# A change to a kernel

A Trainium2 kernel in Tile. Each change is traced through the code before it is run; then its result is given, and at the end why.

## The inputs

From the reference program:

~~~python
kernel_name = 'mk_xattn_ffn_d2_seqx_r4_5add20'
~~~

The reference program's inputs, by name, type and shape:

~~~text
x: float32 [4, 512, 256]
ctx_1024: float32 [4, 512, 256]
L0_xattn_W_diff: float32 [256, 256]
L0_xattn_b_diff: float32 [256]
L0_xattn_ln_g: float32 [256]
L0_xattn_ln_b: float32 [256]
L0_xattn_W1: float32 [1024, 256]
L0_xattn_b1: float32 [1024]
L0_xattn_W2: float32 [256, 1024]
L0_xattn_b2: float32 [256]
L0_ffn_W_in: float32 [256, 256]
L0_ffn_b_in: float32 [256]
L0_ffn_W_gate: float32 [256, 8]
L0_ffn_b_gate: float32 [8]
L0_ffn_W1: float32 [8, 256, 1024]
L0_ffn_b1: float32 [8, 1024]
L0_ffn_W2: float32 [8, 1024, 256]
L0_ffn_b2: float32 [8, 256]
L0_ffn_W_out: float32 [256, 256]
L0_ffn_b_out: float32 [256]
L1_xattn_Wq: float32 [256, 256]
L1_xattn_bq: float32 [256]
L1_xattn_Wk: float32 [256, 256]
L1_xattn_bk: float32 [256]
L1_xattn_Wv: float32 [256, 256]
L1_xattn_bv: float32 [256]
L1_xattn_Wo: float32 [256, 256]
L1_xattn_bo: float32 [256]
L1_ffn_w_red: float32 [256, 16]
L1_ffn_wg: float32 [8, 16]
L1_ffn_W1: float32 [8, 256, 512]
L1_ffn_b1: float32 [8, 512]
L1_ffn_W2: float32 [8, 512, 256]
L1_ffn_b2: float32 [8, 256]
~~~

## The kernel

This version passes the check below. Parts that the changes do not touch are left out, as marked.

~~~python
from contextlib import ExitStack
from itertools import chain
import numpy as np
import concourse.bacc as bacc
import concourse.bass as bass
import concourse.tile as tile
from concourse import mybir
from concourse._compat import with_exitstack
from concourse.bass import ts
from concourse.bass_utils import run_bass_kernel_spmd
from concourse.masks import make_identity
F32 = mybir.dt.float32
AF = mybir.ActivationFunctionType
ALU = mybir.AluOpType
AX = mybir.AxisListType
I32 = mybir.dt.int32
B, S, D = 4, 512, 256
P = 128
NT = S // P
NC = D // P
HD = 1024
NE = 8
H1 = 512
HEADS, DH = 16, 16
NG = 4
RED = 16
LN_EPS = 1e-5
P_EPS = 1e-8
N = B * S
CAP = N
ROW = D + 1
TT = 256
TILES0 = (2 * N + NE * (TT - 1)) // TT
TILES1 = (N + NE * (TT - 1)) // TT
NOWHERE = 1 << 20
@with_exitstack
def xattn_ffn_kernel(ctx: ExitStack, tc: tile.TileContext, a: dict, out: bass.AP):
    nc = tc.nc
    const = ctx.enter_context(tc.tile_pool(name="const", bufs=1))
    wpool = ctx.enter_context(tc.tile_pool(name="weights", bufs=2))
# ... lines 41 to 46 stand in the diff
    def load_batch(b):
        xb = const.tile([P, NT, D], F32, tag=f"x{b}", name=f"x{b}")
        cb = cpool.tile([P, NT, D + 2], F32, tag=f"c{b}", name=f"c{b}")
        nc.sync.dma_start(xb, a["x"][b].rearrange("(p t) d -> p t d", t=NT))
        nc.sync.dma_start(cb[:, :, 0:D], a["ctx_1024"][b].rearrange("(p t) d -> p t d", t=NT))
        nc.gpsimd.memset(cb[:, :, D : D + 2], 1.0)
        xs.append(xb)
        cs.append(cb)
    load_batch(0)
    ident = const.tile([P, P], F32, tag="ident", name="ident")
    make_identity(nc, ident)
    halved = const.tile([P, NT], F32, tag="halved", name="halved")
    nc.gpsimd.memset(halved, -0.5)
    falling = const.tile([P, NT, NE], F32, tag="falling", name="falling")
    for e in range(NE):
        nc.gpsimd.memset(falling[:, :, e : e + 1], float(NE - e))
    def rows(name, n=D):
        w = const.tile([P, NC, n], F32, tag=name, name=name)
        nc.sync.dma_start(w, a[name].rearrange("(c p) n -> p c n", p=P))
        return w
    def columns(name):
        w = const.tile(list(a[name].shape), F32, tag=name, name=name)
        nc.sync.dma_start(w, a[name])
        return w
    def spread_row(name, n=D):
        w = const.tile([P, n], F32, tag=name, name=name)
        nc.sync.dma_start(w, a[name].partition_broadcast(P))
        return w
    def packed(name):
        padded = wpool.tile([P, NC, HEADS, 32], F32, tag="w1", name=f"{name}_in")
        w = const.tile([P, NC, HEADS, DH], F32, tag=name, name=name)
        nc.sync.dma_start(padded, a[name].rearrange("(c p) (h r) -> p c h r", p=P, r=32))
        for c in range(NC):
            nc.gpsimd.tensor_copy(w[:, c, :, :], padded[:, c, :, 1 : 1 + DH])
        return w.rearrange("p c h d -> p c (h d)")
    def packed_column(name):
        w = const.tile([P, NC], F32, tag=name, name=name)
        for hd in range(HEADS):
            c, r = divmod(hd * DH, P)
            g, j = divmod(hd, 4)
            nc.sync.dma_start(w[r : r + DH, c : c + 1], a[name][32 * j + 1 : 32 * j + 1 + DH, g : g + 1])
        return w
    def load_w1(ap, n):
        w = wpool.tile([P, NC, n], F32, tag="w1", name="w1")
        nc.sync.dma_start(w, ap.rearrange("(c p) n -> p c n", p=P))
        return w
    def load_w2(ap, n):
# ... lines 94 to 119 stand in the diff
        before, before, pattern=[[1, P]], compare_op=ALU.is_gt, fill=0.0, base=0, channel_multiplier=-1
    )
    ones = const.tile([P, P], F32, tag="ones", name="ones")
    nc.gpsimd.memset(ones, 1.0)
    region = const.tile([P, NT, NE], F32, tag="region", name="region")
    full = const.tile([P, NE, CAP // TT], F32, tag="full", name="full")
    number = const.tile([P, TILES0, NE], F32, tag="number", name="number")
# ... lines 127 to 139 left out
    PIECES = 16
    def clear(layer):
        n = (NE + 1) * CAP // PIECES
        for i in range(PIECES):
            piece = nc.sync.dma_start(
                sent[layer][i * n : (i + 1) * n, :].rearrange("(p r) w -> p r w", p=P),
                nowhere.unsqueeze(1).to_broadcast([P, n // P, ROW]),
            )
            tc.keep_in_program_order(piece)
# ... lines 149 to 171 stand in the diff
            ps = psT.tile([P, S], F32, tag="psT", name="psTr")
            for t in range(NT):
                nc.tensor.transpose(ps[:, ts(t, P)], src[:, t, ts(c, P)], ident)
            if finish is not None:
                finish(dst[:, c, :], ps, c)
            elif c % 2:
# ... lines 178 to 274 stand in the diff
            more = small.tile([P, NE, CAP // TT], F32, tag="more", name="more")
            nc.vector.tensor_tensor(more, over(n, CAP // TT), full, ALU.is_gt)
            count = small.tile([P, NE], F32, tag="count", name="count")
            nc.vector.tensor_reduce(count, more, AX.X, ALU.add)
            end = small.tile([P, NE], F32, tag="end", name="end")
            nc.vector.tensor_tensor_scan(end, ones[:, 0:NE], count, 0.0, ALU.mult, ALU.add)
            past = small.tile([P, TILES0, NE], F32, tag="past", name="past")
            e = small.tile([P, TILES0], F32, tag="e_of", name="e_of")
# ... lines 283 to 301 left out
        def tiles(self, n_tiles, usual, n, w1_all, w2_all, b1_all, b2_all, func, tp, midp, pm_pool, po_pool, also):
            def load(i):
                e = nc.sync.value_load(self.expert[0:1, i : i + 1], min_val=0, max_val=NE - 1)
                row = nc.sync.value_load(self.row[0:1, i : i + 1], min_val=0, max_val=NE * CAP)
                rows = tp.tile([P, TT // P, ROW], F32, tag="rows", name="rows")
# ... lines 307 to 315 left out
                ps = psT.tile([P, NC, TT // P, P], F32, tag="psT", name="psIn")
# ... lines 317 to 322 left out
            def give(rows, w2, b2, mid):
                y = tp.tile([P, TT // P, D], F32, tag="y", name="y")
                def take(u, po):
                    nc.vector.tensor_tensor(y[:, u, :], po, b2, ALU.add)
                    i = nc.gpsimd.indirect_dma_start(
                        out=came[self.layer][:, :],
                        out_offset=bass.IndirectOffsetOnAxis(ap=rows[:, u, D:ROW].bitcast(I32), axis=0),
                        in_=y[:, u, :],
                        in_offset=None,
                        bounds_check=came[self.layer].shape[0] - 1,
                        oob_is_err=False,
# ... lines 334 to 337 left out
            def run(first, last):
                rows, w1, w2, b1, b2 = load(first)
                inT = turn(rows)
                for i in range(first, last):
                    mid = hidden(w1, n, inT, b1, func, midp, pm_pool)
                    now = rows, w2, b2, mid
                    if i + 1 < last:
                        rows, w1, w2, b1, b2 = load(i + 1)
# ... lines 346 to 351 left out
    def hidden(w1, n, inT, bias, func, midp, psum):
        m = inT.shape[2]
        mid = midp.tile([P, n // P, m], F32, tag="mid", name="mid")
        for k in range(n // P):
            pm = psum.tile([P, m], F32, tag="pm", name="pm")
            for c in range(NC):
                nc.tensor.matmul(pm, w1[:, c, ts(k, P)], inT[:, c, :], start=c == 0, stop=c == NC - 1)
            if func == AF.Relu and k % 2:
                nc.vector.tensor_scalar(mid[:, k, :], pm, bias[:, k : k + 1], 0.0, ALU.add, ALU.max)
            else:
                nc.scalar.activation(mid[:, k, :], pm, func, bias=bias[:, k : k + 1])
        return mid
    def project(mid, w2, psum, use):
        n = mid.shape[1]
        for t in range(mid.shape[2] // P):
            po = psum.tile([P, D], F32, tag="po", name="po")
# ... lines 368 to 385 stand in the diff
    def negated(dst, ps, c):
        if c % 2:
            nc.scalar.mul(dst, ps, -1.0)
        else:
            nc.vector.tensor_scalar(dst, ps, -1.0, None, ALU.mult)
    def affine(dst, ps, c):
        nc.vector.tensor_scalar(dst, ps, ln_g_col[:, c : c + 1], ln_b_col[:, c : c + 1], ALU.mult, ALU.add)
    with tc.tile_pool(name="l0a", bufs=2) as lp, tc.tile_pool(name="l0tmp", bufs=2) as tp, tc.tile_pool(
        name="l0mid", bufs=1
# ... lines 395 to 423 stand in the diff
                pm = pm_pool.tile([P, S], F32, tag="pm", name="pm_sid")
                for c in range(NC):
                    nc.tensor.matmul(pm, lT[:, c, ts(m, P)], dT[:, c, :], start=c == 0, stop=c == NC - 1)
                nc.scalar.activation(es[:, m, :], pm, AF.Exp, scale=-1.0 / D**0.5)
                yield
            neg = tp.tile([P, NT, D], F32, tag="neg", name="neg", bufs=1)
            for t in range(NT):
                pf = po_pool.tile([P, D + 2], F32, tag="po", name="pf")
# ... lines 432 to 439 left out
            diffT = lp.tile([P, NC, S], F32, tag="lT", name="diffT")
# ... lines 441 to 443 left out
            for t in range(NT):
                pd = po_pool.tile([P, D], F32, tag="po", name="pd")
                for c in range(NC):
                    nc.tensor.matmul(pd, diffT[:, c, ts(t, P)], wdT[:, c, :], start=c == 0, stop=c == NC - 1)
                nc.vector.tensor_tensor(f[:, t, :], pd, q[:, t, :], ALU.add)
                yield
        def perceive(b):
            xb, f = xs[b], fs[b]
# ... lines 452 to 457 stand in the diff
            yield
            mid = midp.tile([P, HD // P, S], F32, tag="mid", name="mid")
            for k in range(HD // P):
                pm = pm_pool.tile([P, S], F32, tag="pm", name="pm")
                for c in range(NC):
# ... lines 463 to 468 stand in the diff
                    nc.tensor.matmul(
                        po, mid[:, k, ts(t, P)], w2_mlp[:, k, :], start=k == 0, stop=k == HD // P - 1
                    )
# ... lines 472 to 482 stand in the diff
            vc = wpool.tile([P, NT, D], F32, tag="w2", name="vc")
            cT, kc = kc[:, 0, :, :], kc[:, 1, :, :]
            for c in range(NC):
                ps = psT.tile([P, S], F32, tag="psT", name="psTr1")
                for t in range(NT):
                    nc.tensor.transpose(ps[:, ts(t, P)], cb[:, t, ts(c, P)], ident)
                nc.scalar.copy(cT[:, c, :], ps)
                yield
            for m in range(NC):
                ps = psT.tile([P, S], F32, tag="psT", name="pk")
                for c in range(NC):
                    nc.tensor.matmul(ps, wk[:, c, ts(m, P)], cT[:, c, :], start=c == 0, stop=c == NC - 1)
                nc.scalar.activation(kc[:, m, :], ps, AF.Identity, bias=bk[:, m : m + 1])
                yield
            nc.sync.dma_start(keys[b].rearrange("(m p) s -> p m s", p=P), kc)
            for t in range(0, NT, 2):
                pv = psT.tile([P, 2, D], F32, tag="psT", name="pv")
                for u in range(2):
                    for c in range(NC):
                        nc.tensor.matmul(
                            pv[:, u, :], cT[:, c, ts(t + u, P)], wv[:, c, :], start=c == 0, stop=c == NC - 1
                        )
                    yield
                nc.vector.tensor_tensor(
                    vc[:, t : t + 2, :], pv, bv.unsqueeze(1).to_broadcast([P, 2, D]), ALU.add
# ... lines 508 to 525 stand in the diff
    def places(pool):
        i = len(kTs)
        kT = pool.tile([P, NG, S], F32, tag=f"kT{i}", name=f"kT{i}")
        qT = pool.tile([P, NG, S], F32, tag=f"qT{i}", name=f"qT{i}")
        va = pool.tile([P, NT, HEADS, 32], F32, tag=f"va{i}", name=f"va{i}")
        kTs.append(kT)
        qTs.append(qT)
        vas.append(va)
# ... lines 534 to 540 left out
    def fetch(b):
        kT, va = kTs[b % 2], vas[b % 2]
        for hd in range(HEADS):
            g, r = divmod(hd, 4)
            tc.keep_in_program_order(
                nc.sync.dma_start(kT[32 * r + 1 : 32 * r + 1 + DH, g, :], keys[b][hd * DH : (hd + 1) * DH, :])
            )
            if r == 3:
                yield
        vc = heads.tile([P, NT, HEADS, DH], F32, tag="vc", name="vc1")
        tc.keep_in_program_order(nc.sync.dma_start(vc.rearrange("p t h d -> p (t h d)"), values[b]))
        yield
# ... lines 553 to 603 stand in the diff
            tp, midp, pm_pool, po_pool, early,
        )
        back = came[0].rearrange("(k b p t) d -> k b p t d", k=2, b=B, t=NT)
        for b in range(B):
            y1 = tp.tile([P, NT, D], F32, tag="xn", name="y1")
            y2 = tp.tile([P, NT, D], F32, tag="tT", name="y2")
            nc.sync.dma_start(y1, back[0, b])
            nc.sync.dma_start(y2, back[1, b])
            for t in range(NT):
                nc.vector.tensor_scalar(y1[:, t, :], y1[:, t, :], shares[b][:, 0, t : t + 1], None, ALU.mult)
                nc.vector.scalar_tensor_tensor(
                    y1[:, t, :], y2[:, t, :], shares[b][:, 1, t : t + 1], y1[:, t, :], ALU.mult, ALU.add
                )
            aT = xtp.tile([P, NC, S], F32, tag="xnT", name="aT")
            transposed(aT, y1)
            def add_x(t, po, xb=xs[b]):
                nc.vector.tensor_tensor(xb[:, t, :], po, xb[:, t, :], ALU.add)
# ... lines 621 to 627 stand in the diff
    ) as ps_pool:
        AHEAD = 2
# ... lines 630 to 639 stand in the diff
                for t in range(NT):
                    nc.tensor.transpose(ps[:, ts(t, P)], src[:, t, ts(c, P)], ident)
                nc.scalar.copy(dst[:, c, :], ps)
                yield
        def prepare(b):
            xb = xs[b]
            xn = sp.tile([P, NT, D], F32, tag="xn", name="xn1")
            xnT = xtp.tile([P, NC, S], F32, tag="xnT", name="xnT1")
# ... lines 648 to 652 left out
            for m in range(NC):
                ps = psT.tile([P, S], F32, tag="psT", name="pq")
# ... lines 655 to 658 left out
        def place(b):
# ... lines 660 to 665 left out
            for hd in range(HEADS):
                g, r = divmod(hd, 4)
                m, at = divmod(hd * DH, P)
# ... lines 669 to 698 left out
            pt = psT.tile([P, S], F32, tag="psT", name="pt")
# ... lines 700 to 712 left out
        def divide(i, avs):
            b, g = divmod(i, NG)
            if g == 0:
                ctxs[b] = lp.tile([P, NT, HEADS, DH], F32, tag="ctx", name="ctx")
            ps = psT.tile([P, NT, 4, 32], F32, tag="psT", name="psCtx")
# ... lines 718 to 727 left out
        def finish(b):
            xb = xs[b]
            cxT = xtp.tile([P, NC, S], F32, tag="xnT", name="cxT")
            yield from flipped(cxT, ctxs[b].rearrange("p t h d -> p t (h d)"), "psTr2")
            for t in range(0, NT, 2):
                po = psT.tile([P, 2, D], F32, tag="psT", name="po1")
                for u in range(2):
                    for c in range(NC):
                        nc.tensor.matmul(
                            po[:, u, :], cxT[:, c, ts(t + u, P)], wo[:, c, :], start=c == 0, stop=c == NC - 1
                        )
# ... lines 739 to 781 stand in the diff
            nc.gpsimd.memset(nms[i], 0.0)
        side = []
        exs = {}
        def step():
            while side and next(side[0], "end") == "end":
                side.pop(0)
        with tc.manual_schedule(engines={mybir.EngineType.PE}):
# ... lines 789 to 794 left out
            for i in range(-AHEAD, groups + 1):
                if (i + AHEAD) % NG == 0 and (i + AHEAD) // NG + 1 < B:
                    side.append(prepare((i + AHEAD) // NG + 1))
                for n in range(2 * NT):
# ... lines 799 to 807 left out
                            av = psT.tile([P, S], F32, tag="psT", name="av")
                        weigh(i, t, av)
                    if n == 0 and i >= 0 and i % NG == 0 and i // NG + 1 < B:
                        place(i // NG + 1)
                    if n == 1 and 0 <= i + 1 < groups:
                        put_greatest(i + 1)
                    elif n == 3 and i > 0:
                        divide(i - 1, avs)
                        if i % NG == 0:
# ... lines 817 to 824 stand in the diff
        name="f1mid", bufs=2
# ... lines 826 to 832 stand in the diff
        )
        back = came[1].rearrange("(b p t) d -> b p t d", b=B, t=NT)
        for b in range(B):
            y1 = tp.tile([P, NT, D], F32, tag="y1", name="y1")
            nc.sync.dma_start(y1, back[b])
# ... lines 838 to 885 left out
~~~

## The check

Each version is built for the chip and then run in the instruction-level simulator with its race detector on. The run must end, and the outputs must be finite and agree with the reference within bounds. A version can fail by a data race, a semaphore race, a deadlock, NaN or inf, wrong values, a read of memory that it has not written, or a refusal by the build. The simulator fills memory that was never written with NaN and refuses most reads of bytes that still belong to an earlier tile. Tile gives a tile its slot at its first write; tiles of one tag take their slots in the order in which the code first writes them, while other ready work may be reordered; a deadlock over slots is found when the kernel is built. The race detector takes semaphore waits and drains, with what follows from them, as order. Queue order serves between TensorE's matmuls and transposes, except in the row-tile case below; on another engine it does not order a compute instruction's write after an earlier compute instruction's read, whatever the distance. It also counts as data races, when nothing orders them, two engines on one PSUM bank and 32-partition quadrant, reads included; two matmuls from different row tiles of one tiling mode into one bank and quadrant; and two Pool instructions in which different Q7 cores both read or both write the same 16 partitions, the cores being counted from each operand's start partition. A wait on an engine's compute instruction covers its earlier compute instructions. Most reads of SBUF or PSUM bytes last written under another tensor's name are refused, padding included.

## Change 1, to the kernel above

~~~diff
--- before.py
+++ after.py
@@ -41,6 +41,7 @@
     small = ctx.enter_context(tc.tile_pool(name="small", bufs=3))
     xtp = ctx.enter_context(tc.tile_pool(name="xnT", bufs=2))
     psT = ctx.enter_context(tc.tile_pool(name="psT", bufs=2, space=bass.MemoryType.PSUM))
+    fp0 = ctx.enter_context(tc.tile_pool(name="f0", bufs=1))
     layer0 = ExitStack()
     cpool = layer0.enter_context(tc.tile_pool(name="context", bufs=1))
     xs, cs = [], []
@@ -94,26 +95,31 @@
         w = wpool.tile([P, n // P, D], F32, tag="w2", name="w2")
         nc.sync.dma_start(w, ap.rearrange("(k p) n -> p k n", p=P))
         return w
+    wk, wv = packed("Wk_pad"), rows("L1_xattn_Wv")
+    bk, bv = packed_column("bk_pad"), spread_row("L1_xattn_bv")
+    load_batch(1)
     wdT = rows("WdT")
     b_diff = spread_row("L0_xattn_b_diff")
-    load_batch(1)
     ln_g_col, ln_b_col = columns("ln_g_col"), columns("ln_b_col")
     w1_mlp, b1_mlp = load_w1(a["W1T"], HD), columns("b1_mlp_col")
     b2_mlp, w2_mlp = spread_row("L0_xattn_b2"), load_w2(a["W2T"], HD)
     ln_g, ln_b = spread_row("L0_xattn_ln_g"), spread_row("L0_xattn_ln_b")
-    wk, wv = packed("Wk_pad"), rows("L1_xattn_Wv")
-    bk, bv = packed_column("bk_pad"), spread_row("L1_xattn_bv")
+    w_in = const.tile([P, NC, D + NE], F32, tag="w_in", name="w_in")
+    nc.sync.dma_start(w_in[:, :, 0:D], a["L0_ffn_W_in"].rearrange("(c p) n -> p c n", p=P))
+    w_gate, b_in = rows("L0_ffn_W_gate", NE), columns("b_in_col")
+    b_gate = spread_row("L0_ffn_b_gate", NE)
     load_batch(2)
     load_batch(3)
-    w_in, w_gate, w_out = rows("L0_ffn_W_in"), rows("L0_ffn_W_gate", NE), rows("L0_ffn_W_out")
-    b_in, b_gate, b_out = columns("b_in_col"), spread_row("L0_ffn_b_gate", NE), spread_row("L0_ffn_b_out")
-    wq, bo = packed("Wq_pad"), spread_row("L1_xattn_bo")
-    bq = packed_column("bq_pad")
-    wo = const.tile([P, NC, D], F32, tag="wo", name="wo")
-    for hd in range(HEADS):
-        c, r = divmod(hd * DH, P)
-        nc.sync.dma_start(wo[r : r + DH, c, :], a["Wo_pad"][32 * hd + 1 : 32 * hd + 1 + DH, :])
-    w_red, wg = rows("L1_ffn_w_red", RED), columns("L1_ffn_wg")
+    def load_later():
+        w_out, b_out = rows("L0_ffn_W_out"), spread_row("L0_ffn_b_out")
+        wq, bo = packed("Wq_pad"), spread_row("L1_xattn_bo")
+        bq = packed_column("bq_pad")
+        wo = const.tile([P, NC, D], F32, tag="wo", name="wo")
+        for hd in range(HEADS):
+            c, r = divmod(hd * DH, P)
+            nc.sync.dma_start(wo[r : r + DH, c, :], a["Wo_pad"][32 * hd + 1 : 32 * hd + 1 + DH, :])
+        w_red, wg = rows("L1_ffn_w_red", RED), columns("L1_ffn_wg")
+        return w_out, b_out, wq, bo, bq, wo, w_red, wg
     before = const.tile([P, P], F32, tag="before", name="before")
     nc.gpsimd.memset(before, 1.0)
     nc.gpsimd.affine_select(
@@ -149,23 +155,27 @@
             yield
     keys = [tc.dram_tile([D, S], F32, name=f"keys{b}") for b in range(B)]
     values = [tc.dram_tile([P, NT * D], F32, name=f"values{b}") for b in range(B)]
+    def pad(n):
+        for _ in range(n):
+            yield
     def over(v, n):
         return v.unsqueeze(2).to_broadcast([P, v.shape[1], n])
-    def per_token(v):
-        return v.unsqueeze(1).to_broadcast([P, NT, v.shape[1]])
-    def normalize(dst, src, engine=None):
+    def per_token(v, n=NT):
+        return v.unsqueeze(1).to_broadcast([P, n, v.shape[1]])
+    def normalize(dst, src, engine=None, tts=range(NT)):
         stats = small.tile([P, NT, nc.vector.BN_STATS_DIM], F32, tag="stats", name="stats")
         mv = small.tile([P, NT, nc.vector.BN_AGGR_DIM], F32, tag="mv", name="mv")
         var = small.tile([P, NT], F32, tag="var", name="var")
         rstd = small.tile([P, NT], F32, tag="rstd", name="rstd")
-        for t in range(NT):
+        these = slice(tts[0], tts[-1] + 1)
+        for t in tts:
             nc.vector.bn_stats(stats[:, t, :], src[:, t, 0:D])
             nc.vector.bn_aggr(mv[:, t, :], stats[:, t, :])
-        nc.vector.tensor_scalar(var, mv[:, :, 1], LN_EPS, None, ALU.add)
-        nc.gpsimd.tensor_tensor(rstd, var, halved, ALU.pow)
-        for t in range(NT):
+        nc.vector.tensor_scalar(var[:, these], mv[:, these, 1], LN_EPS, None, ALU.add)
+        nc.gpsimd.tensor_tensor(rstd[:, these], var[:, these], halved[:, these], ALU.pow)
+        for t in tts:
             (engine or nc.vector).tensor_scalar(
-                dst[:, t, :], src[:, t, 0:D], mv[:, t, 0:1], rstd[:, t : t + 1], ALU.subtract, ALU.mult
+                dst[:, t, 0:D], src[:, t, 0:D], mv[:, t, 0:1], rstd[:, t : t + 1], ALU.subtract, ALU.mult
             )
     def transposed(dst, src, finish=None):
         for c in range(NC):
@@ -178,97 +188,71 @@
                 nc.scalar.copy(dst[:, c, :], ps)
             else:
                 nc.vector.tensor_copy(dst[:, c, :], ps)
-    def softmax(p, lg):
-        m = small.tile([P, NT], F32, tag="sm_m", name="sm_m")
-        z = small.tile([P, NT, NE], F32, tag="sm_z", name="sm_z")
+    def first_max(lg, ones, k):
+        n = lg.shape[1]
+        m = small.tile([P, n], F32, tag=f"fm_m{k}", name=f"fm_m{k}")
+        key = small.tile([P, n, NE], F32, tag=f"fm_k{k}", name=f"fm_k{k}")
+        top = small.tile([P, n], F32, tag=f"fm_t{k}", name=f"fm_t{k}")
         nc.vector.tensor_reduce(m, lg, AX.X, ALU.max)
-        nc.vector.tensor_tensor(z, lg, over(m, NE), ALU.subtract)
-        nc.scalar.activation(z, z, AF.Exp)
-        s = small.tile([P, NT], F32, tag="sm_s", name="sm_s")
-        r = small.tile([P, NT], F32, tag="sm_r", name="sm_r")
-        nc.vector.tensor_reduce(s, z, AX.X, ALU.add)
-        nc.vector.reciprocal(r, s)
-        nc.vector.tensor_tensor(p, z, over(r, NE), ALU.mult)
-    def first_max(p, which):
-        m = small.tile([P, NT], F32, tag=f"fm_m{which}", name=f"fm_m{which}")
-        key = small.tile([P, NT, NE], F32, tag=f"fm_k{which}", name=f"fm_k{which}")
-        top = small.tile([P, NT], F32, tag=f"fm_t{which}", name=f"fm_t{which}")
-        one = small.tile([P, NT, NE], F32, tag=f"fm_o{which}", name=f"fm_o{which}")
-        nc.vector.tensor_reduce(m, p, AX.X, ALU.max)
-        nc.vector.tensor_tensor(key, p, over(m, NE), ALU.is_equal)
-        nc.vector.tensor_tensor(key, key, falling, ALU.mult)
+        nc.vector.tensor_tensor(key, lg, over(m, NE), ALU.is_equal)
+        nc.vector.tensor_tensor(key, key, falling[:, 0:n, :], ALU.mult)
         nc.vector.tensor_reduce(top, key, AX.X, ALU.max)
-        nc.vector.tensor_tensor(one, key, over(top, NE), ALU.is_equal)
-        return m, one
+        nc.vector.tensor_tensor(ones[:, :, k, :], key, over(top, NE), ALU.is_equal)
+        return m
     class Dispatch:
-        def __init__(self, layer, pool, psum, tag):
+        def __init__(self, layer, pool):
             self.layer, self.pool, self.group = layer, pool, f"send{layer}"
-            self.psum, self.tag = psum, tag
             self.seen = pool.tile([P, NT + 1, NE], F32, tag="seen0", name="seen0")
             nc.vector.memset(self.seen[:, 0, :], 0.0)
-        def rows_of(self, b, T, picks, bufs=2):
-            rows = []
+        def rows_of(self, b, picks, pool):
+            self.rows = []
             for k in range(picks):
-                r = self.pool.tile([P, NT, ROW], F32, tag=f"rows{k}", name=f"rows{k}", bufs=bufs)
+                r = pool.tile([P, NT, ROW], F32, tag=f"rows{k}", name=f"rows{k}", bufs=1)
                 nc.gpsimd.iota(
                     r[:, :, D:ROW].bitcast(I32), pattern=[[1, NT], [0, 1]], base=k * N + b * S, channel_multiplier=NT
                 )
-                rows.append(r)
-            self.rows = rows
-            for half in range(2):
-                ps = psT.tile([P, 2, NC, P], F32, tag="psT", name="psRow")
-                for t in range(2):
-                    for c in range(NC):
-                        nc.tensor.transpose(ps[:, t, c, :], T[:, c, ts(2 * half + t, P)], ident)
-                for k, r in enumerate(rows):
-                    dst = r[:, 2 * half : 2 * half + 2, 0:D]
-                    src = ps.rearrange("p t c n -> p t (c n)")
-                    if k or picks == 1:
-                        nc.scalar.copy(dst, src)
-                    else:
-                        nc.vector.tensor_copy(dst, src)
-                yield
-        def send(self, b, ones_of):
+                self.rows.append(r)
+            return self.rows
+        def send(self, b, tts, chosen, psum, tag):
             pool, seen = self.pool, self.seen
-            for t in range(NT):
-                for k, one in enumerate(ones_of):
-                    nc.vector.tensor_tensor(seen[:, t + 1, :], seen[:, t + (k > 0), :], one[:, t, :], ALU.add)
-            both = ones_of[0]
-            if len(ones_of) == 2:
-                both = small.tile([P, NT, NE], F32, tag="both", name="both")
-                nc.vector.tensor_tensor(both, ones_of[0], ones_of[1], ALU.add)
-            rank = self.psum.tile([P, NT, NE], F32, tag=self.tag, name="rank")
+            n, picks = chosen.shape[1:3]
+            these = slice(tts[0], tts[-1] + 1)
+            both = chosen[:, :, 0, :]
+            if picks == 2:
+                both = small.tile([P, n, NE], F32, tag="both", name="both")
+                nc.vector.tensor_tensor(both, chosen[:, :, 0, :], chosen[:, :, 1, :], ALU.add)
+            for t in tts:
+                nc.vector.tensor_tensor(seen[:, t + 1, :], seen[:, t, :], both[:, t - tts[0], :], ALU.add)
+            rank = psum.tile([P, n, NE], F32, tag=tag, name="rank")
             nc.tensor.matmul(rank, before, both, start=True, stop=False)
-            nc.tensor.matmul(rank, ones, seen[:, 0:NT, :], start=False, stop=True)
-            place = small.tile([P, NT, NE], F32, tag="place", name="place")
-            nc.vector.tensor_tensor(place, rank, region, ALU.add)
-            slots = []
-            for k, one in enumerate(ones_of):
-                mine = small.tile([P, NT, NE], F32, tag=f"mine{k}", name=f"mine{k}")
-                at = small.tile([P, NT], F32, tag=f"at{k}", name=f"at{k}")
-                slot = pool.tile([P, NT], I32, tag=f"slot{k}", name=f"slot{k}", bufs=2)
-                nc.vector.tensor_tensor(mine, place, one, ALU.mult)
-                nc.vector.tensor_reduce(at, mine, AX.X, ALU.add)
-                nc.vector.tensor_copy(slot, at)
-                slots.append(slot)
-            for t in range(NT):
+            nc.tensor.matmul(rank, ones, seen[:, these, :], start=False, stop=True)
+            place = small.tile([P, n, NE], F32, tag="place", name="place")
+            mine = small.tile([P, n, picks, NE], F32, tag="mine", name="mine")
+            at = small.tile([P, n, picks], F32, tag="at", name="at")
+            slot = pool.tile([P, n, picks], I32, tag="slot", name="slot", bufs=2)
+            nc.vector.tensor_tensor(place, rank, region[:, 0:n, :], ALU.add)
+            nc.vector.tensor_tensor(
+                mine, chosen, place.unsqueeze(2).to_broadcast([P, n, picks, NE]), ALU.mult
+            )
+            nc.vector.tensor_reduce(at, mine, AX.X, ALU.add)
+            nc.vector.tensor_copy(slot, at)
+            for t in tts:
                 for k, r in enumerate(self.rows):
                     i = nc.gpsimd.indirect_dma_start(
                         out=sent[self.layer][:, :],
-                        out_offset=bass.IndirectOffsetOnAxis(ap=slots[k][:, t : t + 1], axis=0),
+                        out_offset=bass.IndirectOffsetOnAxis(ap=slot[:, t - tts[0], k : k + 1], axis=0),
                         in_=r[:, t, :],
                         in_offset=None,
-                        bounds_check=(NE + 1) * CAP - 1,
-                        oob_is_err=False,
                     )
                     tc.declare_no_dep(i.ins, group=self.group, reason="rows of their own")
                     tc.add_to_no_dep_group(self.group, i.ins)
-            nxt = pool.tile([P, NT + 1, NE], F32, tag=f"seen{(b + 1) % 2}", name=f"seen{b + 1}")
-            nc.vector.tensor_copy(nxt[:, 0, :], seen[:, NT, :])
-            self.seen = nxt
-        def plan(self, tiles):
+            if tts[-1] == NT - 1:
+                nxt = pool.tile([P, NT + 1, NE], F32, tag=f"seen{(b + 1) % 2}", name=f"seen{b + 1}")
+                nc.vector.tensor_copy(nxt[:, 0, :], seen[:, NT, :])
+                self.seen = nxt
+        def plan(self, psum, tag):
             pool = self.pool
-            pn = self.psum.tile([P, NE], F32, tag=self.tag, name="pn")
+            pn = psum.tile([P, NE], F32, tag=tag, name="pn")
             nc.tensor.matmul(pn, ones, self.seen[:, 0, :], start=True, stop=True)
             n = small.tile([P, NE], F32, tag="n", name="n")
             nc.vector.tensor_copy(n, pn)
@@ -368,18 +352,17 @@
             for k in range(n):
                 nc.tensor.matmul(po, mid[:, k, ts(t, P)], w2[:, k, :], start=k == 0, stop=k == n - 1)
             use(t, po)
-    def probabilities(p, log, src, pool):
-        th = pool.tile([P, NT, D], F32, tag="th", name="th")
+    def probabilities(p, log, src):
         s = small.tile([P, NT], F32, tag="pr_s", name="pr_s")
         r = small.tile([P, NT], F32, tag="pr_r", name="pr_r")
-        nc.scalar.activation(th, src, AF.Tanh)
+        nc.scalar.activation(p, src, AF.Tanh)
         yield
-        nc.vector.tensor_scalar(th, th, 0.499, 0.5, ALU.mult, ALU.add)
-        nc.vector.tensor_reduce(s, th, AX.X, ALU.add)
+        nc.vector.tensor_scalar(p, p, 0.499, 0.5, ALU.mult, ALU.add)
+        nc.vector.tensor_reduce(s, p, AX.X, ALU.add)
         nc.vector.tensor_scalar(s, s, P_EPS, None, ALU.add)
         nc.vector.reciprocal(r, s)
         for t in range(NT):
-            nc.vector.tensor_scalar(p[:, t, :], th[:, t, :], r[:, t : t + 1], P_EPS, ALU.mult, ALU.max)
+            nc.vector.tensor_scalar(p[:, t, :], p[:, t, :], r[:, t : t + 1], P_EPS, ALU.mult, ALU.max)
         yield
         nc.scalar.activation(log, p, AF.Ln)
         yield
@@ -395,29 +378,32 @@
     ) as midp, tc.tile_pool(
         name="l0p_m", bufs=3, space=bass.MemoryType.PSUM
     ) as pm_pool, tc.tile_pool(name="l0p_o", bufs=3, space=bass.MemoryType.PSUM) as po_pool:
-        fs = {}
-        def attend(b):
+        qs, ps_, logs, fs = {}, {}, {}, {}
+        def front(b):
             xb, cb = xs[b], cs[b]
-            q = lp.tile([P, NT, D], F32, tag="q", name=f"q{b}")
-            qp = tp.tile([P, NT, D], F32, tag="qp", name="qp")
-            ql = tp.tile([P, NT, D], F32, tag="ql", name="ql")
+            q = qs[b] = lp.tile([P, NT, D], F32, tag="q", name=f"q{b}")
+            qp = ps_[b] = tp.tile([P, NT, D], F32, tag="qp", name="qp")
+            ql = logs[b] = tp.tile([P, NT, D], F32, tag="ql", name="ql")
             kp = tp.tile([P, NT, D], F32, tag="kp", name="kp", bufs=1)
             kl = tp.tile([P, NT, D], F32, tag="kl", name="kl", bufs=1)
             normalize(q, xb)
             yield
-            of_q, of_k = probabilities(qp, ql, q, tp), probabilities(kp, kl, cb[:, :, 0:D], tp)
+            of_q, of_k = probabilities(qp, ql, q), probabilities(kp, kl, cb[:, :, 0:D])
             for _ in of_k:
                 next(of_q)
                 yield
-            nc.gpsimd.tensor_tensor(qp, qp, kp, ALU.subtract)
+            nc.vector.tensor_tensor(qp, qp, kp, ALU.subtract)
+            nc.gpsimd.tensor_tensor(q, q, per_token(b_diff), ALU.add)
+            yield
             nc.vector.tensor_tensor(ql, ql, kl, ALU.subtract)
-            nc.gpsimd.tensor_tensor(q, q, per_token(b_diff), ALU.add)
+            yield
+        def attend(b):
+            cb, q = cs[b], qs[b]
             dT = xtp.tile([P, NC, S], F32, tag="xnT", name="dT")
             lT = lp.tile([P, NC, S], F32, tag="lT", name="lT")
-            yield
-            transposed(dT, qp)
-            yield
-            transposed(lT, ql)
+            transposed(dT, ps_[b])
+            yield
+            transposed(lT, logs[b])
             yield
             es = lp.tile([P, NT, S], F32, tag="es", name="es", bufs=1)
             for m in range(NT):
@@ -452,6 +438,7 @@
             h = tp.tile([P, NT, D], F32, tag="h", name="h", bufs=1)
             normalize(h, f)
             nc.gpsimd.tensor_tensor(f, f, per_token(b2_mlp), ALU.add)
+            nc.gpsimd.tensor_tensor(xb, xb, per_token(ln_b), ALU.add)
             yield
             hT = xtp.tile([P, NC, S], F32, tag="xnT", name="hT")
             transposed(hT, h, affine)
@@ -463,6 +450,7 @@
                     nc.tensor.matmul(pm, w1_mlp[:, c, ts(k, P)], hT[:, c, :], start=c == 0, stop=c == NC - 1)
                 nc.scalar.activation(mid[:, k, :], pm, AF.Gelu, bias=b1_mlp[:, k : k + 1])
                 yield
+            o = tp.tile([P, NT, D], F32, tag="h", name="o", bufs=1)
             for t in range(NT):
                 po = po_pool.tile([P, D], F32, tag="po", name="po")
                 for k in range(HD // P):
@@ -472,11 +460,107 @@
                     if k % 4 == 3:
                         yield
                 nc.vector.tensor_tensor(f[:, t, :], po, f[:, t, :], ALU.add)
-            o = tp.tile([P, NT, D], F32, tag="h", name="o", bufs=1)
-            normalize(o, f)
-            nc.gpsimd.tensor_tensor(o, o, per_token(ln_g), ALU.mult)
-            nc.gpsimd.tensor_tensor(xb, xb, per_token(ln_b), ALU.add)
-            nc.gpsimd.tensor_tensor(xb, xb, o, ALU.add)
+                if t % 2:
+                    two = range(t - 1, t + 1)
+                    normalize(o, f, tts=two)
+                    for dst, x, y, op in (o, o, per_token(ln_g, 2), ALU.mult), (xb, xb, o, ALU.add):
+                        y = y[:, t - 1 : t + 1, :] if y is o else y
+                        nc.vector.tensor_tensor(dst[:, t - 1 : t + 1, :], x[:, t - 1 : t + 1, :], y, op)
+                    made.add((b, t // 2))
+        def gate_weights():
+            ps = psT.tile([P, NC, D], F32, tag="psT", name="psW")
+            for m in range(NC):
+                for c in range(NC):
+                    nc.tensor.transpose(ps[:, m, ts(c, P)], w_in[:, c, ts(m, P)], ident)
+            turned = xtp.tile([P, NC, D], F32, tag="xnT", name="turned")
+            nc.scalar.copy(turned, ps)
+            b_all = xtp.tile([P, NC, P], F32, tag="xnT", name="b_all")
+            nc.vector.tensor_copy(b_all, b_in.unsqueeze(2).to_broadcast([P, NC, P]))
+            yield
+            pg = psT.tile([P, NC, NE], F32, tag="psT", name="pw")
+            for c in range(NC):
+                for m in range(NC):
+                    nc.tensor.matmul(
+                        pg[:, c, :], turned[:, m, ts(c, P)], w_gate[:, m, :], start=m == 0, stop=m == NC - 1
+                    )
+            nc.vector.tensor_copy(w_in[:, :, D : D + NE], pg)
+            pb = psT.tile([P, D + NE], F32, tag="psT", name="pb")
+            for c in range(NC):
+                nc.tensor.matmul(pb[:, ts(c, P)], b_all[:, c, :], ident, start=True, stop=True)
+            for c in range(NC):
+                nc.tensor.matmul(pb[:, D : D + NE], b_all[:, c, :], w_gate[:, c, :], start=c == 0, stop=c == NC - 1)
+            nc.vector.tensor_copy(b_row, pb)
+            nc.vector.tensor_tensor(b_row[:, D : D + NE], b_row[:, D : D + NE], b_gate, ALU.add)
+            yield
+        def select_weights():
+            sq = small.tile([NE, RED], F32, tag="wg_sq", name="wg_sq")
+            nrm = small.tile([NE, 1], F32, tag="wg_n", name="wg_n")
+            nc.vector.tensor_tensor(sq, wg, wg, ALU.mult)
+            nc.vector.tensor_reduce(nrm, sq, AX.X, ALU.add)
+            nc.vector.tensor_scalar(nrm, nrm, 1e-8, None, ALU.max)
+            nc.gpsimd.tensor_tensor(nrm, nrm, halved[0:NE, 0:1], ALU.pow)
+            nc.vector.tensor_scalar(sq, wg, nrm, None, ALU.mult)
+            yield
+            pw = psT.tile([P, S], F32, tag="psT", name="pw")
+            nc.tensor.transpose(pw[0:RED, D : D + NE], sq, ident[0:NE, 0:NE])
+            for c in range(NC):
+                nc.tensor.transpose(pw[0:RED, ts(c, P)], w_red[:, c, :], ident)
+            turned = xtp.tile([P, NC, S], F32, tag="xnT", name="turned")
+            nc.vector.tensor_copy(turned[0:RED, 0, 0 : D + NE], pw[0:RED, 0 : D + NE])
+            yield
+            pg = psT.tile([P, NC, NE], F32, tag="psT", name="pw")
+            for c in range(NC):
+                nc.tensor.matmul(
+                    pg[:, c, :], turned[0:RED, 0, ts(c, P)], turned[0:RED, 0, D : D + NE], start=True, stop=True
+                )
+            nc.vector.tensor_copy(w_sel, pg)
+            yield
+        def choose(b, half):
+            while (b, half) not in made:
+                yield
+            xb, two = xs[b], range(2 * half, 2 * half + 2)
+            these = slice(2 * half, 2 * half + 2)
+            if half == 0:
+                xns[b] = tp.tile([P, NT, D], F32, tag="neg", name="xn", bufs=1)
+                send.rows_of(b, 2, tp)
+            xn, to = xns[b], list(send.rows)
+            normalize(xn, xb, tts=two)
+            yield
+            ps = psT.tile([P, NC, 2, P], F32, tag="psT", name="psGate")
+            for c in range(NC):
+                for u, t in enumerate(two):
+                    nc.tensor.transpose(ps[:, c, u, :], xn[:, t, ts(c, P)], ident)
+            xnT = tp.tile([P, NC, 2 * P], F32, tag="gT", name="gT", bufs=1)
+            nc.scalar.copy(xnT, ps.rearrange("p c u n -> p c (u n)"))
+            yield
+            lg = small.tile([P, 2, NE], F32, tag="lg", name="lg")
+            pts = []
+            for u, t in enumerate(two):
+                pt = po_pool.tile([P, D + NE], F32, tag="po", name="pt")
+                for c in range(NC):
+                    nc.tensor.matmul(pt, xnT[:, c, ts(u, P)], w_in[:, c, :], start=c == 0, stop=c == NC - 1)
+                nc.vector.tensor_tensor(lg[:, u, :], pt[:, D : D + NE], b_row[:, D : D + NE], ALU.add)
+                nc.vector.tensor_tensor(to[0][:, t, 0:D], pt[:, 0:D], b_row[:, 0:D], ALU.add)
+            nc.scalar.copy(to[1][:, these, 0:D], to[0][:, these, 0:D])
+            yield
+            chosen = small.tile([P, 2, 2, NE], F32, tag="chosen", name="chosen")
+            m1 = first_max(lg, chosen, 0)
+            rest = small.tile([P, 2, NE], F32, tag="rest", name="rest")
+            nc.vector.scalar_tensor_tensor(rest, chosen[:, :, 0, :], -1e30, lg, ALU.mult, ALU.add)
+            m2 = first_max(rest, chosen, 1)
+            yield
+            send.send(b, two, chosen, po_pool, "po")
+            nc.gpsimd.tensor_tensor(xb[:, these, :], xb[:, these, :], per_token(b_out, 2), ALU.add)
+            yield
+            if half == 0:
+                shares.append(fp0.tile([P, 2, NT], F32, tag=f"share{b}", name=f"share{b}"))
+            share = shares[b][:, :, these]
+            nc.vector.tensor_tensor(share[:, 1, :], m2, m1, ALU.subtract)
+            nc.scalar.activation(share[:, 1, :], share[:, 1, :], AF.Exp)
+            nc.vector.tensor_scalar(share[:, 0, :], share[:, 1, :], 1.0, None, ALU.add)
+            nc.vector.reciprocal(share[:, 0, :], share[:, 0, :])
+            nc.vector.tensor_tensor(share[:, 1, :], share[:, 1, :], share[:, 0, :], ALU.mult)
+            yield
         def remember(b):
             cb = cs[b]
             kc = wpool.tile([P, 2, NC, S], F32, tag="w1", name="kc")
@@ -508,18 +592,26 @@
                 )
                 yield
             nc.sync.dma_start(values[b], vc.rearrange("p t d -> p (t d)"))
-        def part(steps, n):
-            for _ in range(n):
-                next(steps, None)
-                yield
         def together(*steps):
             steps = [x for x in steps if x is not None]
             while steps:
                 steps = [x for x in steps if next(x, "end") != "end"]
+        made, xns, shares = set(), {}, []
+        send = Dispatch(0, fp0)
+        w_sel = fp0.tile([P, NC, NE], F32, tag="w_sel", name="w_sel")
+        b_row = fp0.tile([P, D + NE], F32, tag="b_row", name="b_row")
+        both = lambda b: chain(choose(b, 0), choose(b, 1))
         clear0 = clear(0)
-        together(attend(0))
-        for b in range(B):
-            together(perceive(b), attend(b + 1) if b + 1 < B else None, remember(b), part(clear0, PIECES // B))
+        together(front(0))
+        together(remember(0))
+        together(attend(0), remember(1), front(1))
+        w_out, b_out, wq, bo, bq, wo, w_red, wg = load_later()
+        together(gate_weights())
+        together(select_weights())
+        together(perceive(0), attend(1), front(2), clear0)
+        together(perceive(1), both(0), attend(2), front(3))
+        together(perceive(2), both(1), attend(3))
+        together(perceive(3), both(2), remember(2), both(3), remember(3))
     layer0.close()
     heads = ctx.enter_context(tc.tile_pool(name="heads", bufs=1))
     kTs, vas, qTs = [], [], []
@@ -553,51 +645,12 @@
         for t in range(NT):
             tc.keep_in_program_order(nc.gpsimd.tensor_copy(va[:, t, :, 1 : 1 + DH], vc[:, t, :, :]))
             yield
-    with tc.tile_pool(name="f0", bufs=1) as fp, tc.tile_pool(name="f0tmp", bufs=2) as tp, tc.tile_pool(
+    with tc.tile_pool(name="f0tmp", bufs=2) as tp, tc.tile_pool(
         name="f0mid", bufs=2
     ) as midp, tc.tile_pool(
         name="f0p_m", bufs=3, space=bass.MemoryType.PSUM
     ) as pm_pool, tc.tile_pool(name="f0p_o", bufs=3, space=bass.MemoryType.PSUM) as po_pool:
-        send = Dispatch(0, fp, po_pool, "po")
-        shares = []
-        for b in range(B):
-            xb = xs[b]
-            xn = tp.tile([P, NT, D], F32, tag="xn", name="xn")
-            normalize(xn, xb)
-            nc.gpsimd.tensor_tensor(xb, xb, per_token(b_out), ALU.add)
-            xnT = xtp.tile([P, NC, S], F32, tag="xnT", name="xnT")
-            transposed(xnT, xn)
-            tT = tp.tile([P, NC, S], F32, tag="tT", name=f"tT{b}")
-            for m in range(NC):
-                pm = pm_pool.tile([P, S], F32, tag="pm", name="pm_in")
-                for c in range(NC):
-                    nc.tensor.matmul(pm, w_in[:, c, ts(m, P)], xnT[:, c, :], start=c == 0, stop=c == NC - 1)
-                nc.vector.tensor_scalar(tT[:, m, :], pm, b_in[:, m : m + 1], None, ALU.add)
-            pg = po_pool.tile([P, NT, NE], F32, tag="po", name="pg")
-            for t in range(NT):
-                for c in range(NC):
-                    nc.tensor.matmul(
-                        pg[:, t, :], tT[:, c, ts(t, P)], w_gate[:, c, :], start=c == 0, stop=c == NC - 1
-                    )
-            lg = small.tile([P, NT, NE], F32, tag="lg", name="lg")
-            nc.vector.tensor_tensor(lg, pg, per_token(b_gate), ALU.add)
-            p = small.tile([P, NT, NE], F32, tag="p", name="p")
-            softmax(p, lg)
-            m1, one1 = first_max(p, 1)
-            rest = small.tile([P, NT, NE], F32, tag="rest", name="rest")
-            nc.vector.scalar_tensor_tensor(rest, one1, -2.0, p, ALU.mult, ALU.add)
-            m2, one2 = first_max(rest, 2)
-            tot = small.tile([P, NT], F32, tag="tot", name="tot")
-            nc.vector.tensor_tensor(tot, m1, m2, ALU.add)
-            nc.vector.reciprocal(tot, tot)
-            share = fp.tile([P, 2, NT], F32, tag=f"share{b}", name=f"share{b}")
-            nc.vector.tensor_tensor(share[:, 0, :], m1, tot, ALU.mult)
-            nc.vector.tensor_tensor(share[:, 1, :], m2, tot, ALU.mult)
-            shares.append(share)
-            for _ in send.rows_of(b, tT, 2):
-                pass
-            send.send(b, [one1, one2])
-        send.plan(TILES0)
+        send.plan(po_pool, "po")
         early = chain(places(heads), fetch(0))
         send.tiles(
             TILES0, 2 * N // TT + 4, HD, a["L0_ffn_W1"], a["L0_ffn_W2"], a["b1_0_col"], a["L0_ffn_b2"], AF.Relu,
@@ -621,7 +674,6 @@
             project(aT, w_out, po_pool, add_x)
     after = ExitStack()
     fp = after.enter_context(tc.tile_pool(name="f1", bufs=1))
-    wgT = fp.tile([RED, NE], F32, tag="wgT", name="wgT")
     shares1 = []
     with tc.tile_pool(name="l1a", bufs=2) as lp, tc.tile_pool(name="l1s", bufs=1) as sp, tc.tile_pool(
         name="l1p_s", bufs=6, space=bass.MemoryType.PSUM
@@ -630,10 +682,7 @@
         groups = B * NG
         ctxs, qcs = {}, {}
         clear1 = clear(1)
-        send = Dispatch(1, fp, psT, "psT")
-        def pad(n):
-            for _ in range(n):
-                yield
+        send = Dispatch(1, fp)
         def flipped(dst, src, name):
             for c in range(NC):
                 ps = psT.tile([P, S], F32, tag="psT", name=name)
@@ -739,43 +788,31 @@
                 nc.vector.tensor_tensor(xb[:, t : t + 2, :], po, xb[:, t : t + 2, :], ALU.add)
                 yield
         def choose(b):
-            xn = sp.tile([P, NT, D], F32, tag="xn", name="xn2")
+            (to,) = send.rows_of(b, 1, fp)
             xnT = xtp.tile([P, NC, S], F32, tag="xnT", name="xnT2")
-            normalize(xn, xs[b], nc.gpsimd if b < B - 1 else nc.vector)
+            normalize(to, xs[b], nc.gpsimd if b < B - 1 else nc.vector)
             yield from pad(2)
-            yield from flipped(xnT, xn, "psTr3")
-            pr = psT.tile([P, S], F32, tag="psT", name="pr")
-            for c in range(NC):
-                nc.tensor.matmul(pr[0:RED, :], w_red[:, c, :], xnT[:, c, :], start=c == 0, stop=c == NC - 1)
-            xr = sp.tile([RED, S], F32, tag="xr", name="xr")
-            nc.vector.tensor_copy(xr, pr[0:RED, :])
-            yield
-            yield from send.rows_of(b, xnT, 1, bufs=1)
+            yield from flipped(xnT, to, "psTr3")
             pg = psT.tile([P, NT, NE], F32, tag="psT", name="pg1")
             for t in range(NT):
-                nc.tensor.matmul(pg[:, t, :], xr[:, ts(t, P)], wgT, start=True, stop=True)
+                for c in range(NC):
+                    nc.tensor.matmul(
+                        pg[:, t, :], xnT[:, c, ts(t, P)], w_sel[:, c, :], start=c == 0, stop=c == NC - 1
+                    )
             lg = small.tile([P, NT, NE], F32, tag="lg", name="lg1")
             nc.vector.tensor_copy(lg, pg)
-            p = small.tile([P, NT, NE], F32, tag="p", name="p1")
-            softmax(p, lg)
-            m1, one1 = first_max(p, 1)
+            chosen = small.tile([P, NT, 1, NE], F32, tag="chosen", name="chosen1")
+            m1 = first_max(lg, chosen, 0)
+            yield from pad(2)
+            send.send(b, range(NT), chosen, psT, "psT")
             score = fp.tile([P, NT], F32, tag=f"score{b}", name=f"score{b}")
-            nc.vector.tensor_copy(score, m1)
+            z = small.tile([P, NT, NE], F32, tag="z", name="z")
+            nc.vector.tensor_tensor(z, lg, over(m1, NE), ALU.subtract)
+            nc.scalar.activation(z, z, AF.Exp)
+            nc.vector.tensor_reduce(score, z, AX.X, ALU.add)
+            nc.vector.reciprocal(score, score)
             shares1.append(score)
-            yield from pad(2)
-            send.send(b, [one1])
-            yield
-        sq = small.tile([NE, RED], F32, tag="wg_sq", name="wg_sq")
-        nrm = small.tile([NE, 1], F32, tag="wg_n", name="wg_n")
-        nc.vector.tensor_tensor(sq, wg, wg, ALU.mult)
-        nc.vector.tensor_reduce(nrm, sq, AX.X, ALU.add)
-        nc.scalar.activation(nrm, nrm, AF.Sqrt)
-        nc.vector.tensor_scalar(nrm, nrm, 1e-4, None, ALU.max)
-        nc.vector.reciprocal(nrm, nrm)
-        nc.vector.tensor_scalar(sq, wg, nrm, None, ALU.mult)
-        pw = psT.tile([P, S], F32, tag="psT", name="pw")
-        nc.tensor.transpose(pw[0:RED, 0:NE], sq, ident[0:NE, 0:NE])
-        nc.vector.tensor_copy(wgT, pw[0:RED, 0:NE])
+            yield
         nms = []
         for i in range(2):
             nms.append(sp.tile([P, NT, 4, 32], F32, tag=f"nm{i}", name="nm"))
@@ -817,8 +854,8 @@
                             side += [finish(i // NG - 1), choose(i // NG - 1)]
                     else:
                         step()
-                    if n % 4 == 3 and 0 <= i:
-                        next(clear1, None)
+                    if n % 2 and 0 <= i < NG:
+                        next(clear1)
             while side:
                 step()
     with tc.tile_pool(name="f1tmp", bufs=2) as tp, tc.tile_pool(
@@ -826,7 +863,7 @@
     ) as midp, tc.tile_pool(
         name="f1p_m", bufs=3, space=bass.MemoryType.PSUM
     ) as pm_pool, tc.tile_pool(name="f1p_o", bufs=3, space=bass.MemoryType.PSUM) as po_pool:
-        send.plan(TILES1)
+        send.plan(psT, "psT")
         send.tiles(
             TILES1, N // TT + 3, H1, a["L1_ffn_W1"], a["L1_ffn_W2"], a["b1_1_col"], a["L1_ffn_b2"], AF.Gelu,
             tp, midp, pm_pool, po_pool, iter(()),
~~~

### Trace

1. Hunks in order.
 - Pool `fp0` ("f0", bufs=1) opens before `cpool`.
 - Weight loads are reordered. `w_in` grows to [P, 2, 264], and `load_later` defers `w_out`, `wq`, `wo`, `w_red`, `wg`.
 - `pad` moves up, and `normalize` takes `tts`.
 - `softmax` goes. `first_max` writes `ones[:, :, k, :]`.
 - `Dispatch` loses its psum and tag. `rows_of` only makes rows and iota. `send` takes a token-tile range and one `slot` tile.
 - `probabilities` works in place, so tag `th` goes.
 - `attend` is split into `front` and `attend`. `perceive` finishes in halves and records `made`.
 - New are `gate_weights`, `select_weights` and a layer 0 `choose(b, half)` using tags `neg`, `gT`, `rows0/1`, `po`, `psT`.
 - The together-rounds are rewritten. The old layer 0 gate loop goes.
 - Layer 1 `choose` uses `w_sel`. `clear1` is stepped by bare `next`.

2. Loads. Tag `w1` (bufs=2) is first written as Wk_in, `w1_mlp`, kc0, kc1, Wq_in, kc2, kc3. `w1_mlp` lives until `perceive(3)`. The others up to kc2 rotate through the other slot, and kc3 takes that of `w1_mlp` once `perceive(3)` has read it. Tag `w2` is `w2_mlp`, vc0 to vc3, first written in that order. Names from `load_later` are bound before `select_weights` and `both(0)`, their first readers.

3. `gate_weights`. `w_in[:, c, ts(m, P)]` (rows d, columns h) is transposed to `ps[:, m, ts(c, P)]`, 512 fp32, one bank. `pg[:, c, :]` sums h over m: W_in·W_gate for d in c. The groups run one after another on disjoint columns. The second start clears bits, not data (PSUM page of the Trainium skill), and the first group is already finished. `pb[:, ts(c,P)]` gives b_in[n, c] on every partition through `ident`. `pb[:, D:D+NE]` sums b_in·W_gate. `pb` is 1056 bytes, one bank. Both `xnT` slots are taken by `turned` and `b_all`; neither needs a third. Every byte of `b_row` and of `w_in` columns 256..263 is written before `choose` reads it.

4. `select_weights`. The pow on [8,1] gives 1/sqrt(max(s,1e-8)), which equals the old max(norm,1e-4) form. `pw` columns 256..263 come from `sq` (8x16 to 16x8), columns 0..255 from `w_red` (128x16 to 16x128). The copy reads rows 0:16, columns 0:264, all written. Does the K=8 transpose meet another row tile in the bank? Both start at row 0, and the K=128 one covers the whole array, so they are not two row tiles of one mode. The later K=16 matmul reads `turned[0:RED, 0, ...]`, which the copy wrote. `w_sel[d,e]` is w_red·wg normalised.

5. `normalize` halves: t=0,1 write stats, mv, var, rstd columns 0:2, and the scalars read the same columns. For half 1, fresh `small` tiles are written and read at 2:4 only. No unwritten column is read.

6. `front`: `probabilities` yields three times; the loop calls `next(of_q)` three times, so no StopIteration escapes. `q` (bufs=2): q2 is written in the round of `attend(1)`, when q0's last reader, `attend(0)`, is already in earlier code. `qp` and `ql` follow the same count.

7. `perceive`: tag `h` (bufs=1): `o` is created early but first written at t=1, after `transposed(hT, h)`, the last read of `h`. `y is o` holds only for the second tuple; halves 0:2 and 2:4 match `per_token(ln_g, 2)`. xb has `ln_b` added before `o`, and `front(b)`, which reads the original x, comes in earlier code. The sum is unchanged.

8. Tag `neg` (bufs=1) is shared by `xn` and attend's `neg`: can they deadlock? In the round with `both(0)` and `attend(2)`, choose half 0 has six yields, so call 7 writes `xn` for half 1. `attend(2)` uses calls 1 and 2 for dT and lT and calls 3 to 6 for es, and reaches `neg` in call 7. `neg` waits until `xn` is released, and the last read of `xn` is the `psGate` transpose in call 8, later in the code. That transpose needs a `psT` slot, freed by the copies into `attend(2)`'s lT, whose `psT` tiles come after half 0's psGate. The half 0 `gT` was read by the pt matmuls in call 3, before any `pf`. So `xn` is released without a `po` slot held by `pf`. The first two `pf` tiles may hold two of the three `po` slots, but then `neg` gets its slot and they drain. The half 1 pt (call 9) only queues behind them. No cycle. `attend(3)` with `both(1)` has the same counts.

9. Last round: are `send.rows` of batches 2 and 3 mixed? `both(2)` ends in call 13 (12 yields). `perceive(3)` yields 1+1+8+4=14 times before `made.add((3, 0))`, in call 15. `both(3)` starts `rows_of` only then.

10. Layer 0 `choose`: `pt[:, 0:D] + b_row` is xn·W_in + b_in, the old row data. Logits carry b_in·W_gate + b_gate. `-1e30` times the chosen mask excludes the first pick. The share exp(l2-l1)/(1+exp(l2-l1)) is the old ratio. `b_out` is added to xb after `normalize` reads it. `shares` grows at half 0 of batches 0..3, so `shares[b]` is valid.

11. `send`: seen[t+1]=seen[t]+both. The rank matmul reads `seen[:, these]`, written for t and t+1. Half 1 starts from seen[2], left by half 0. The `mine` product has three free dims [n, picks, 8], legal for the instruction. Without `bounds_check`, slots stay below 8·2048, inside 9·2048 rows. Half 1 writes `r[:, 2:4]` while DMAs read `r[:, 0:2]`: disjoint bytes. The next batch's iota needs the single `rows` slot, released after those DMAs.

12. Clears: `clear0` finishes its 16 pieces in the `perceive(0)` round, before any send, and the scatters are undeclared only against their own group. `clear1`: n=1,3,5,7 for i=0..3 gives 16 `next` calls against 16 yields, no StopIteration. The first layer 1 send follows i=4.

13. Layer 1: `to` is [P, 4, 257]; normalize writes 0:D, and iota wrote D. Score 1/sum(exp(lg-m)) equals the top probability. The `rank` tile in `psT` is released by `place`.

14. Space: the l0 phase loses `th` (8 KiB), gains rows0/1 (8224 B), gT (2 KiB) and `fp0` of a few KiB. The total cannot be formed. The rest of `plan` (lines 283 to 301) is left out; whether it names `tiles` or `self.psum` is not visible.

15. Weighing. No certain fault was found. The riskiest access is `xn` on the `neg` slot beside attend's `neg`; it is closed by the copies that free `psT` needing no later `po` tile. What remains is unseen lines, space, and near-ties moved by the folded gate weights. The version is expected to pass.

Verdict before the run: it passes the check (chance of passing: 77 in 100).

### Result

The version passed the check. It also gave the right result on a Trainium2 chip.

## Why change 1 passed

A near version produced NaN or inf:

~~~text
NonfiniteError: came1_221 has 8704 nan elements, 6.640625%
~~~

From that version to this one:

~~~diff
--- before.py
+++ after.py
@@ -855,6 +855,6 @@
                     else:
                         step()
-                    if n % 4 == 3 and 0 <= i:
-                        next(clear1, None)
+                    if n % 2 and 0 <= i < NG:
+                        next(clear1)
             while side:
                 step()
~~~

The place that could break is the order of `clear(1)` against the layer 1 scatter into `sent`. Each of the 16 pieces writes `nowhere` over 18432 / 16 = 1152 rows, so a piece issued after `send.send` wipes those rows already sent that it covers.

This version steps at odd `n` for `0 <= i < NG`: 4 × 4 = 16 calls, all done by i = 3. `choose(0)` joins `side` only at i = 4, n = 3.

The near version stepped twice per `i`, up to i = 7. `finish` takes 4 steps and the new `choose` sends in its 7th call, so the send comes at step 11, i = 6, n = 0, if `side` was otherwise empty. Twelve pieces were out by then; the other four cover rows 13824 and up. With `region` at multiples of `CAP` (lines left out), these include expert 7's rows from 14336.

Such rows carry no valid target, so `came` stays unwritten. The message fits: 8704 = 34 × 256 elements, 6.640625% of one batch's 512 × 256. That the 34 rows are expert 7's is likely, not shown.

The starting kernel had the same stepping. Its `choose` sent in call 10, on the same assumption about `side` at i = 6, n = 5, after the piece for rows 13824 to 14975 at n = 3, which holds all of batch 0's expert 7 slots. The rule comes from the code.

The trace in hindsight. Step 12 decided it: it counts 16 calls for i = 0 to 3 against 16 yields and sets the first layer 1 send after i = 4. It did not work out how narrowly the old stepping held, and step 15 named the `neg` slot as the riskiest access instead. Steps 11 (slots below 8·2048), 14 (space, `plan`) and partly 8 (where `neg` is first written) rest on left-out lines. The pass settles the doubts about space, the `plan` signature, the shared `neg` slot and near-ties, for the tested inputs; the chip run also gave the right result.

To carry over. When a change shortens a generator that shares a step loop with a background clear, recount at which trip the first write into the cleared buffer is issued, and check that every piece covering its rows is issued earlier.
